# A change to a kernel

A Trainium2 kernel in raw Bass. Each change is traced through the code before it is run; then its result is given, and at the end why.

## The kernel

This version passes the check below. Parts that the changes do not touch are left out, as marked.

~~~python
from contextlib import ExitStack
import concourse.bass as bass
from concourse import mybir
F32 = mybir.dt.float32
F32R = mybir.dt.float32r
ALU = mybir.AluOpType
ACT = mybir.ActivationFunctionType
AX_X = mybir.AxisListType.X
P = 128
B, N = 8, 256
T = B * N
TILES = T // P
H, HD = 16, 8
E, I = 64, 64
PAIRS = E // 2
GROUPS = 4
GT = T // GROUPS
GTILES = GT // P
LT = 2 * GTILES
UNITS = H // 2
CHUNKS = H // 4
MT = N // P
UC = 2 * MT * N
VW = 32
VH = HD + 1
VB = H * VH + VW - VH + 1
# ... lines 27 to 34 left out
SCALE_B = HD ** -0.5
AHEAD = UNITS + 3
# ... lines 37 to 42 stand in the diff
        self.eng, self.sem, self.n = eng, sem, 0
    def do(self, ins):
        ins.then_inc(self.sem, 1)
        self.n += 1
    def sync(self):
        self.eng.wait_ge(self.sem, self.n)
def hybrid(nc, x, consts, wA, wB, bqk, brow, rwT, wexp, out):
    ctx = ExitStack()
    def sem(name):
        return ctx.enter_context(nc.semaphore(name))
    c_d = nc.dram_tensor("routing_coefficients", [E, T], F32, kind="Internal").ap()
    with ctx:
        def keep(name, shape, dt=F32):
            return ctx.enter_context(nc.sbuf_tensor(name, shape, dt))
        X = keep("X", [P, TILES, P])
        cst = keep("cst", [P, P])
        wa = keep("wa", [P, 4 * P])
        wo_b = keep("wo_b", [P, P])
# ... lines 61 to 63 left out
        eps_s = keep("eps_s", [P, 1])
        one_c = keep("one_c", [P, 1])
        stats = [keep(f"stats{g}", [P, GTILES, 6]) for g in range(GROUPS)]
        mv = [keep(f"mv{g}", [P, GTILES, 2]) for g in range(GROUPS)]
        std = [keep(f"std{g}", [P, GTILES]) for g in range(GROUPS)]
        rstd = [keep(f"rstd{g}", [P, GTILES]) for g in range(GROUPS)]
# ... lines 70 to 74 left out
        ident = cst[:, 0:P]
        vt = keep("vt", [P, TILES, VB])
        ps = ctx.enter_context(nc.psum_tensor("ps", [P, 8 * 512], F32))
        def bank(n, k=1):
            return ps[:, 512 * n:512 * (n + k)]
        with ExitStack() as att:
            def sb(name, shape, dt=F32):
                return att.enter_context(nc.sbuf_tensor(name, shape, dt))
# ... lines 83 to 120 left out
        with ExitStack() as late:
# ... lines 122 to 131 left out
            with ExitStack() as att_b:
                def sb_(name, shape, dt=F32):
                    return att_b.enter_context(nc.sbuf_tensor(name, shape, dt))
                b_qt = sb_("b_qt", [P, CHUNKS, T], F32R)
                b_kt = sb_("b_kt", [P, CHUNKS, T], F32R)
                q2 = [sb_(f"q2{k}", [P, CHUNKS, N], F32R) for k in range(2)]
# ... lines 138 to 141 left out
                with ExitStack() as pre_b:
# ... lines 143 to 148 left out
                    rope = [pb_(f"rope{k}", [P, GT]) for k in range(2)]
                    b_qh = [pb_(f"b_qh{g}", [P, GT], F32R) for g in range(2)]
# ... lines 151 to 158 stand in the diff
            with ExitStack() as ffn:
                def sb(name, shape, dt=F32):
                    return ffn.enter_context(nc.sbuf_tensor(name, shape, dt))
                xh = sb("xh", [P, T], F32R)
# ... lines 163 to 166 left out
                zr = sb("zr", [P, FF_TOK], F32R)
                sg = [sb(f"sg{s}", [P, FF_TOK]) for s in range(2)]
                cT = [sb(f"cT{g}", [E, GT]) for g in range(2)]
                cbc = [sb(f"cbc{s}", [P, T]) for s in range(4)]
# ... lines 171 to 178 stand in the diff
                    perm = sr("perm", [P, 2, P])
# ... lines 180 to 206 stand in the diff
        s_in = sem("late_inputs_loaded")
        s_bin = sem("b_inputs_loaded")
        s_out = sem("output_stored")
        s_phase = sem("phase_done")
        s_mark = sem("wait_carrier")
        s_eps = sem("eps_ready")
        s_blk = sem("blocks_ready")
        s_sel = sem("selectors_ready")
        s_wn = sem("natural_weights_ready")
# ... lines 216 to 235 left out
        s_outL = sem("selected_left_copied")
        s_outR = sem("selected_right_copied")
# ... lines 238 to 247 left out
        s_oP = sem("o_token_major_in_psum")
        s_on = sem("o_normalised")
        s_oT = sem("oT_in_psum")
        s_oTs = sem("oT_ready")
        s_wo = sem("projection_in_psum")
        s_ores = sem("attention_added")
        s_pbx = sem("projection_bias_added")
# ... lines 255 to 264 left out
        s_mx = sem("b_max_read")
        s_ms = sem("b_max_split_ready")
# ... lines 267 to 269 left out
        s_q2 = sem("b_shifted_q_ready")
        s_s2 = sem("b_shifted_in_psum")
        s_e = sem("b_weights_ready")
        s_bpv = sem("b_pv_in_psum")
        s_bev = sem("b_pv_copied")
        s_fstat = sem("f_stats_ready")
        s_fstd = sem("f_std_ready")
        s_foff = sem("f_offsets_ready")
        s_boff = sem("b_offsets_ready")
        s_fxn = sem("f_xn_ready")
        s_fxnT = sem("f_xnT_in_psum")
        s_fxT = sem("f_xT_ready")
        s_xh = sem("x_high_ready")
        s_xl = sem("x_low_ready")
        s_ch = sem("coefT_ready")
        s_lg = sem("logits_in_psum")
        s_sc = sem("scores_ready")
# ... lines 287 to 308 left out
        def meet(eng, n):
            eng.sem_inc(s_phase, 1)
            eng.wait_ge(s_phase, 5 * n)
        def lap(f, i, g):
            return GROUPS * f + 2 * i + g + 1
        def group(i, g, width=GT):
            return bass.ds(i * (2 * width) + g * width, width)
        def tok(s, m=0, n=N):
# ... lines 317 to 322 stand in the diff
        def _(sp):
            x_tiles = x.rearrange("b (m p) d -> p (b m) d", p=P)
            def load_x(g):
                tiles = slice(g * GTILES, (g + 1) * GTILES)
                sp.dma_start(X[:, tiles, :], x_tiles[:, tiles, :]).then_inc(s_x[g], 16)
# ... lines 328 to 387 left out
            sp.wait_ge(s_in, 16 * 4)
            sp.wait_ge(s_bin, 16 * 5)
            load_second(0)
            sp.sem_inc(s_phase, 1)
            first_coefs(0)
# ... lines 393 to 402 stand in the diff
            out_tiles = out.rearrange("b (m p) d -> p (b m) d", p=P)
            for c in range(FF_STEPS):
                sp.wait_ge(s_res, FF_STEPS + c + 1)
                tiles = slice(c * GTILES, (c + 1) * GTILES)
                sp.dma_start(out_tiles[:, tiles, :], X[:, tiles, :]).then_inc(s_out, 16)
            sp.wait_ge(s_out, 16 * FF_STEPS)
        @block.tensor
        def _(pe):
            def mm(o, l, r, start=True, stop=True, **kw):
                return pe.matmul(o, l, r, start=start, stop=stop, **kw)
            def rows(j):
                return slice(32 * j, 32 * (j + 1))
            SLOTS = (2, 4, 6, 0)
# ... lines 416 to 542 left out
            def pv(v, s, c, w, out, keys=range(MT)):
                for mt in keys:
                    for j in range(4):
                        h = 4 * c + j
                        col = (j * MT + mt) * N
                        last = mm(out[rows(j), :],
                                  v[:, MT * s + mt, h * VH:h * VH + VW], w[:, col:col + N],
                                  start=(mt == 0), stop=(mt == MT - 1), tile_position=(0, 32 * j))
                return last
# ... lines 552 to 575 left out
            def samples_a():
                diff(0)
                recip(0)
                for s in range(B):
                    for u in range(UNITS):
                        U = s * UNITS + u
# ... lines 582 to 680 left out
            def keep_busy(n, k):
# ... lines 682 to 700 stand in the diff
                    pe.wait_ge(s_q2, U // (UNITS // 2) + 1)
# ... lines 702 to 705 left out
                for i in range(2):
                    if scores and V >= 1:
                        pe.wait_ge(s_mx, 2 * (V - 1) + i + 1)
                    for half in range(MT):
# ... lines 710 to 713 left out
                        if shifted:
                            last = b_shifted_step(U, half, i)
                            if half == MT - 1 and i == 1:
                                last.then_inc(s_s2, 1)
            def b_max_transposed(s):
                pe.wait_ge(s_ms, s + 1)
                if s == 0:
# ... lines 721 to 726 stand in the diff
            def b_max_selected(s, half):
                if half == 0:
                    pe.wait_ge(s_mr, s + 1)
                else:
                    pe.wait_ge(s_q2, 2 * s + 1)
# ... lines 732 to 734 left out
            def b_max_step(V):
                s, at = (V - UNITS) // UNITS, (V - UNITS) % UNITS
                if V >= UNITS and at == 0:
                    b_max_transposed(s)
# ... lines 739 to 749 stand in the diff
                for V in range(2, AHEAD):
                    b_tiles(-1, V)
                    b_max_step(V)
                    if V >= AHEAD - 3:
                        keep_busy(2, 6)
                for U in range(B * UNITS + 3):
                    V = U + AHEAD
                    b_tiles(U, V)
                    if U >= 3:
# ... lines 759 to 810 stand in the diff
                pe.wait_ge(s_cf, 2 * f + i + 1)
                for g in range(2):
                    for j in range(GTILES):
                        last = pe.transpose(bank(2 * g + 1)[0:E, j * P:(j + 1) * P],
                                            coef[:, g * GTILES + j, :], ident)
                    last.then_inc(s_cT, 1)
            def gate_up(n, slot, chunk, first):
                cols = slice(chunk * FF_TOK, (chunk + 1) * FF_TOK)
                hi, lo = whi[slot], wlo[slot]
                for b, read, done in ((0, s_sg, s_g), (1, s_h1, s_u_)):
                    if not first:
                        pe.wait_ge(read, n - 1)
                    for k, (l, r) in enumerate(((hi, xh), (hi, xl), (lo, xh))):
                        last = mm(bank(4 + 2 * (chunk % 2) + b), l[:, b * P:(b + 1) * P], r[:, cols],
                                  start=(k == 0), stop=(k == 2))
                    last.then_inc(done, 1)
# ... lines 827 to 841 stand in the diff
                    rope_tables()
                    pe.wait_ge(s_natc, 1)
                pe.wait_ge(s_sc, lap(f, 1, 1))
                pe.wait_ge(s_xh, lap(f, 1, 1))
# ... lines 846 to 898 left out
            pe.sem_inc(s_phase, 1)
            experts(0)
# ... lines 901 to 907 stand in the diff
            pe.wait_ge(s_cT, 2 * GROUPS)
            pe.sem_inc(s_phase, 1)
            experts(1)
        @block.scalar
        def _(act):
            st = Steps(act, s_act)
            def norm_std(stage, g):
                act.wait_ge(s_stat, GROUPS * stage + g + 1)
                act.activation(std[g][:, :], mv[g][:, :, 1], ACT.Sqrt, bias=eps_s[:, 0:1]).then_inc(s_std, 1)
            SLOTS = (2, 4, 6, 0)
# ... lines 918 to 1058 left out
            def prepare_b():
# ... lines 1060 to 1066 left out
                for g in range(GROUPS):
# ... lines 1068 to 1074 left out
                    if g + 2 < GROUPS:
                        xT_b(g + 2)
# ... lines 1077 to 1086 stand in the diff
                        act.wait_ge(s_s2, U + 1)
                        if C >= CHUNKS:
                            act.wait_ge(s_bpv, C - CHUNKS + 1)
                        act.activation(wr[:, C % CHUNKS, U % 2 * UC:(U % 2 + 1) * UC], bank(2 + 2 * (U % 2), 2), ACT.Exp,
# ... lines 1091 to 1106 stand in the diff
                act.wait_ge(s_fstat, GROUPS * f + g + 1)
                act.activation(std[g][:, :], mv[g][:, :, 1], ACT.Sqrt, bias=eps_s[:, 0:1]).then_inc(s_fstd, 1)
            def f_norm_apply_group(f, g):
                act.wait_ge(s_foff, GROUPS * f + g + 1)
                for j in range(GTILES):
                    last = act.activation(f_xn[g][:, j, :], X[:, g * GTILES + j, :], ACT.Identity,
                                          bias=f_off[g][:, j:j + 1], scale=rstd[g][:, j:j + 1])
                last.then_inc(s_fxn, 1)
            def f_norm_apply(f, i):
                for g in (2 * i, 2 * i + 1):
                    f_norm_apply_group(f, g)
            def f_norm_copy_group(f, i, g):
                act.wait_ge(s_fxnT, lap(f, i, g))
                act.activation(f_xT[2 * i + g][:, :], bank(spare(f, i, g)), ACT.Copy).then_inc(s_fxT, 1)
                act.activation(xh[:, group(i, g)], bank(spare(f, i, g)), ACT.Copy).then_inc(s_xh, 1)
            def f_norm_copy(f, i):
                for g in range(2):
                    f_norm_copy_group(f, i, g)
# ... lines 1125 to 1132 stand in the diff
                    act.wait_ge(s_cst[g], 16 * (2 * f + i) + CR_SCR)
                    act.activation(cT[g][:, :], bank(2 * g + 1)[0:E, :], ACT.Copy).then_inc(s_ch, 1)
# ... lines 1135 to 1139 left out
            def f_norm_apply_first(f):
                act.wait_ge(s_foff, 3)
                for j in range(GTILES):
                    last = act.activation(f_xn[2][:, j, :], X[:, 2 * GTILES + j, :], ACT.Identity,
                                          bias=f_off[2][:, j:j + 1], scale=rstd[2][:, j:j + 1])
                last.then_inc(s_fxn, 1)
            def f_norm_apply_last(f):
                act.wait_ge(s_foff, 4)
                for j in range(GTILES):
                    last = act.activation(f_xn[3][:, j, :], X[:, 3 * GTILES + j, :], ACT.Identity,
                                          bias=f_off[3][:, j:j + 1], scale=rstd[3][:, j:j + 1])
                last.then_inc(s_fxn, 1)
            def prepare_f(f):
                if f == 0:
                    act.wait_ge(s_fxn, 2)
                    f_norm_apply_first(f)
                    scores(f, 0)
                    f_norm_std(f, 3)
# ... lines 1158 to 1172 stand in the diff
                for c in range(2):
                    silu((PAIRS + 1) * FF_STEPS * f + c, c, None)
# ... lines 1175 to 1207 left out
            act.sem_inc(s_phase, 1)
            experts(0)
# ... lines 1210 to 1216 stand in the diff
            act.wait_ge(s_phase, 5 * 4)
            act.wait_ge(s_ch, 2 * GROUPS + CR_GRP)
            act.sem_inc(s_phase, 1)
            experts(1)
        @block.gpsimd
        def _(pool):
            def natural(w):
                return w.rearrange("p (u g d) -> p g d u", g=2, d=HD)
# ... lines 1225 to 1288 left out
            def prepare_b():
# ... lines 1290 to 1301 left out
                pool.tensor_copy(to_m, of_m).then_inc(s_sel, 1)
            def samples_b():
                xb = X[:, :, :]
# ... lines 1305 to 1310 stand in the diff
                pool.tensor_copy(whi[slot][:, :], wraw[raw][:, :]).then_inc(s_whi, 1)
                pool.wait_ge(s_whi, n)
                pool.tensor_tensor(wlo[slot][:, :], wraw[raw][:, :], whi[slot][:, :],
# ... lines 1314 to 1323 left out
            def prepare_experts(f):
                pool.memset(zr[:, :].bitcast(F32), 0.0).then_inc(s_z, 1)
                split(0, 3, (PAIRS + 1) * f + 1, 16 * ((PAIRS // 2 + 1) * f + 1))
# ... lines 1327 to 1336 left out
            pool.sem_inc(s_phase, 1)
            experts(0)
            meet(pool, 3)
# ... lines 1340 to 1347 stand in the diff
        @block.vector
        def _(dve):
            st = Steps(dve, s_dve)
# ... lines 1351 to 1360 left out
            def norm_apply(g, to, done):
                for j in range(GTILES):
                    last = dve.tensor_scalar(to[:, j, :], X[:, g * GTILES + j, :], mv[g][:, j, 0:1],
                                             rstd[g][:, j:j + 1], ALU.subtract, ALU.mult)
                last.then_inc(done, 1)
# ... lines 1366 to 1374 left out
            SLOTS = (2, 4, 6, 0)
# ... lines 1376 to 1458 left out
            def route_bests(f, i):
                dve.wait_ge(s_sc, lap(f, i, 1))
                step(dve.tensor_tensor(sfc[:, :, :], sc[i][:, :, :],
                                       eb_s[:, :].unsqueeze(1).broadcast_to([P, LT, E]), ALU.add))
                v = by_group
                step(dve.tensor_tensor(top[0][:, :, :], v[:, :, 0:4], v[:, :, 4:8], ALU.max),
                     dve.tensor_tensor(second[0][:, :, :], v[:, :, 0:4], v[:, :, 4:8], ALU.min))
# ... lines 1466 to 1474 left out
            def route_masks(f, i):
                tiles(lambda j: dve.max(g8[:, j, :], gs[:, j, :]))
                tiles(lambda j: dve.match_replace(gr[:, j, :], g8[:, j, :], gs[:, j, :], -BIG))
                step(dve.tensor_scalar(gm[:, :, :], gr[:, :, 0:8], -BIG, None, ALU.is_equal))
# ... lines 1479 to 1494 left out
            def marks():
                st.do(dve.memset(gs[:, :, 8:12], BIG))
            def lows(f, i):
                for g in range(2):
                    dve.wait_ge(s_xh, lap(f, i, g))
                    dve.tensor_tensor(xl[:, group(i, g)], f_xT[2 * i + g][:, :], xh[:, group(i, g)],
                                      ALU.subtract).then_inc(s_xl, 1)
            def f_offset(f, g):
                dve.wait_ge(s_fstd, GROUPS * f + g + 1)
                st.do(dve.reciprocal(rstd[g][:, :], std[g][:, :]))
                st.sync()
                dve.scalar_tensor_tensor(f_off[g][:, :], mv[g][:, :, 0], -1.0, rstd[g][:, :],
                                         ALU.mult, ALU.mult).then_inc(s_foff, 1)
# ... lines 1508 to 1521 left out
            def rope_signs():
                first = ident.rearrange("p (h d) -> p h d", d=HD)[:, :, 0:HD // 2]
                st.do(dve.tensor_reduce(halves[:, :], first, AX_X, ALU.add))
                st.sync()
                st.do(dve.tensor_reduce(sgn[:, :], halves[:, :], AX_X, ALU.add))
# ... lines 1527 to 1546 stand in the diff
                    dve.wait_ge(s_D, U + 1)
                    if U % 2 == 0 and C >= XR:
                        dve.wait_ge(s_S, C - XR + 1)
                    at = slice(U % 2 * UC, (U % 2 + 1) * UC)
                    dve.tensor_scalar(xr[:, C % XR, at], bank(0, 2), 0.0, None, ALU.max).then_inc(s_N, 1)
                def ratio(U):
                    C = U // 2
                    at = slice(U % 2 * UC, (U % 2 + 1) * UC)
# ... lines 1555 to 1579 left out
                def transposed(s):
                    dve.wait_ge(s_oT, s + 1)
                    if s >= 1:
                        dve.wait_ge(s_wo, s)
                    dve.tensor_copy(oT[:, :], bank(6)[:, 0:N]).then_inc(s_oTs, 1)
                def residual(s):
                    dve.wait_ge(s_wo, s + 1)
                    xg = X[:, MT * s:MT * (s + 1), :]
                    dve.tensor_tensor(xg, xg, bank(7)[:, 0:N].rearrange("p (m d) -> p m d", d=P), ALU.add
                                      ).then_inc(s_ores, 1)
                for s in range(B):
                    for u in range(UNITS):
                        U = s * UNITS + u
# ... lines 1593 to 1680 left out
            def samples_b():
                def head_max(U):
                    c, j0 = U % UNITS // 2, 2 * (U % 2)
                    for i in range(2):
                        dve.wait_ge(s_s1, 2 * U + i + 1)
                        dve.tensor_reduce(mx[:, c, j0 + i, :], bank(i).rearrange("p (t m) -> p t m", t=MT),
                                          AX_X, ALU.max).then_inc(s_mx, 1)
                def max_split(s):
# ... lines 1689 to 1691 left out
                    rows = mtok[:, :, :].rearrange("p t (j x) -> p t j x", x=32)[:, :, :, 0:8]
                    rows = rows.rearrange("p t j (c e) -> p t j c e", e=2)
# ... lines 1694 to 1700 left out
                def max_rows(s):
                    dve.wait_ge(s_mT, s + 1)
                    if s >= 1:
                        dve.wait_ge(s_mq, 2 * s)
                    dve.tensor_copy(mxT[:, :], bank(7)[:, 0:N]).then_inc(s_mr, 1)
                def shift(s, half):
                    dve.wait_ge(s_mq, 2 * s + half + 1)
# ... lines 1708 to 1733 stand in the diff
                    if c >= 2:
                        dve.wait_ge(s_oT, B + c - 1)
# ... lines 1736 to 1768 stand in the diff
                dve.scalar_tensor_tensor(b_off[g][:, :], mv[g][:, :, 0], -1.0, rstd[g][:, :],
                                         ALU.mult, ALU.mult).then_inc(s_boff, 1)
# ... lines 1771 to 1806 left out
                def residual(c):
                    dve.wait_ge(s_yP, FF_STEPS * f + c + 1)
                    xg = X[:, c * GTILES:(c + 1) * GTILES, :]
                    dve.tensor_tensor(xg, xg, bank(4 + c).rearrange("p (t d) -> p t d", d=P),
                                      ALU.add).then_inc(s_res, 1)
# ... lines 1812 to 1835 left out
            dve.sem_inc(s_phase, 1)
# ... lines 1837 to 1843 stand in the diff
            dve.wait_ge(s_phase, 5 * 4)
            dve.wait_ge(s_cf, 4)
            dve.sem_inc(s_phase, 1)
            experts(1)
_OUTS = [((8, 256, 128), "float32")]
def _feature_order():
    import numpy as np
    g, d, u = (a.ravel() for a in np.meshgrid(np.arange(2), np.arange(HD), np.arange(UNITS), indexing="ij"))
    head = 2 * u + g
    return head * HD + d, head, d
def _constants():
# ... lines 1855 to 1857 left out
    _, head, d = _feature_order()
    c[np.arange(P), C_HS + head] = 1.0
    half = HD // 2
# ... lines 1861 to 1900 left out
    for i, (shape, dtype) in enumerate(_OUTS):
# ... lines 1902 to 1906 left out
~~~

## The check

Each version is built for the chip and then run in the instruction-level simulator with its race detector on. The run must end, and the outputs must be finite and agree with the reference within bounds. A version can fail by a data race, a semaphore race, a deadlock, NaN or inf, wrong values, a read of memory that it has not written, or a refusal by the build. The simulator fills memory that was never written with NaN and refuses most reads of bytes that still belong to an earlier tile. The race detector takes semaphore waits and drains, with what follows from them, as order. Queue order serves between TensorE's matmuls and transposes, except in the row-tile case below; on another engine it does not order a compute instruction's write after an earlier compute instruction's read, whatever the distance. It also counts as data races, when nothing orders them, two engines on one PSUM bank and 32-partition quadrant, reads included; two matmuls from different row tiles of one tiling mode into one bank and quadrant; and two Pool instructions in which different Q7 cores both read or both write the same 16 partitions, the cores being counted from each operand's start partition. A wait on an engine's compute instruction covers its earlier compute instructions. Most reads of SBUF or PSUM bytes last written under another tensor's name are refused, padding included.

## Change 1, to the kernel above

~~~diff
--- before.py
+++ after.py
@@ -37,6 +37,7 @@
 CR_GRP, CR_SCR = 2, 16
 CR_WS, CR_HL, CR_H, CR_YD = 1, 2, 5, 5
 ROUTE_SCALE = 2.5
+ROUTE_PAD = 7424
 C_ID, C_HS, C_ROT, C_COS, C_SIN, C_END = 0, 128, 144, 272, 784, 1296
 class Steps:
     def __init__(self, eng, sem):
@@ -151,8 +152,8 @@
                     b_ql = [pb_(f"b_ql{g}", [P, GT], F32R) for g in range(2)]
                     b_kh = [pb_(f"b_kh{g}", [P, GT], F32R) for g in range(2)]
                     b_kl = [pb_(f"b_kl{g}", [P, GT], F32R) for g in range(2)]
+                o_all = sb_("o_all", [P, CHUNKS, T])
                 wr = sb_("wr", [P, CHUNKS, 2 * UC])
-                o_all = sb_("o_all", [P, CHUNKS, T])
                 b_rden = [sb_(f"b_rden{g}", [P, H, 4]) for g in range(2)]
                 b_otok = [sb_(f"b_otok{g}", [P, 4, P]) for g in range(2)]
                 b_oT = [sb_(f"b_oT{g}", [P, 4 * P]) for g in range(2)]
@@ -171,8 +172,6 @@
                 with ExitStack() as rtr:
                     def sr(name, shape, dt=F32):
                         return rtr.enter_context(nc.sbuf_tensor(name, shape, dt))
-                    def two(name, shape, dt=F32):
-                        return [sr(f"{name}{g}", shape, dt) for g in range(2)]
                     rope_in = sr("rope_in", [P, 2 * GT])
                     w_in = sr("w_in", [P, 2 * P])
                     bqk_s = sr("bqk_s", [P, 2])
@@ -180,27 +179,28 @@
                     halves = sr("halves", [P, H])
                     f_xn = [sr(f"f_xn{g}", [P, GTILES, P]) for g in range(GROUPS)]
                     f_xT = [sr(f"f_xT{g}", [P, GT]) for g in range(GROUPS)]
-                    f_off = [sr(f"f_off{g}", [P, GTILES]) for g in range(GROUPS)]
-                    sc = two("sc", [P, LT, E])
-                    sfc = sr("sfc", [P, LT, E])
-                    top = [sr(f"top{k}", [P, LT * 8, w]) for k, w in enumerate((4, 2, 1))]
-                    second = [sr(f"second{k}", [P, LT * 8, w]) for k, w in enumerate((4, 2, 1))]
-                    lesser = [sr(f"lesser{k}", [P, LT * 8, w]) for k, w in enumerate((2, 1))]
-                    gs = sr("gs", [P, LT, 12])
-                    g8 = sr("g8", [P, LT, 8])
-                    gr = sr("gr", [P, LT, 12])
-                    gm = sr("gm", [P, LT, 8])
-                    mk = sr("mk", [P, LT, E])
-                    k8 = sr("k8", [P, LT, 8])
-                    mr = sr("mr", [P, LT, E])
-                    wsel = sr("wsel", [P, LT, E])
-                    wsum = sr("wsum", [P, LT])
-                    wrec = sr("wrec", [P, LT])
-                    coef = sr("coef", [P, LT, E])
+                    f_off = b_off
                 hf = [sb(f"hf{s}", [P, FF_PAIR]) for s in range(2)]
                 hh = [sb(f"hh{s}", [P, FF_PAIR], F32R) for s in range(4)]
                 hl = [sb(f"hl{s}", [P, FF_PAIR], F32R) for s in range(4)]
                 yT = sb("yT", [P, T])
+                sb("route_pad", [P, ROUTE_PAD])
+                sc = [sb(f"sc{g}", [P, LT, E]) for g in range(2)]
+                sfc = sb("sfc", [P, LT, E])
+                top = [sb(f"top{k}", [P, LT * 8, w]) for k, w in enumerate((4, 2, 1))]
+                second = [sb(f"second{k}", [P, LT * 8, w]) for k, w in enumerate((4, 2, 1))]
+                lesser = [sb(f"lesser{k}", [P, LT * 8, w]) for k, w in enumerate((2, 1))]
+                gs = sb("gs", [P, LT, 12])
+                g8 = sb("g8", [P, LT, 8])
+                gr = sb("gr", [P, LT, 12])
+                gm = sb("gm", [P, LT, 8])
+                mk = sb("mk", [P, LT, E])
+                k8 = sb("k8", [P, LT, 8])
+                mr = sb("mr", [P, LT, E])
+                wsel = sb("wsel", [P, LT, E])
+                wsum = sb("wsum", [P, LT])
+                wrec = sb("wrec", [P, LT])
+                coef = sb("coef", [P, LT, E])
         s_x = [sem(f"x_group_loaded{g}") for g in range(GROUPS)]
         s_id = sem("identity_loaded")
         s_wa = sem("a_weights_loaded")
@@ -317,6 +317,9 @@
             return slice(s * N + m, s * N + m + n)
         def side(g):
             return 3 * (g % 2)
+        def unit_b(U):
+            G = U // UNITS
+            return 4 * (G % 2) + U % UNITS // 2, G // 2, 2 * (U % 2)
         def gtok(g):
             return slice(g * GT, (g + 1) * GT)
         @block.sync
@@ -393,10 +396,13 @@
             sp.wait_ge(s_phase, 5 * 2)
             experts_phase(0)
             meet(sp, 3)
-            meet(sp, 4)
+            sp.sem_inc(s_phase, 1)
+            sp.wait_ge(s_q2, 2 * B)
             load_first(1)
             load_second(1)
             sp.sem_inc(s_phase, 1)
+            sp.wait_ge(s_s2, B * UNITS)
+            sp.wait_ge(s_oTs, B + CHUNKS)
             first_coefs(1)
             sp.wait_ge(s_phase, 5 * 5)
             experts_phase(1)
@@ -682,19 +688,22 @@
                 for _ in range(k):
                     mm(bank(n), sel[:, S_QH].rearrange("p c r -> p (c r)"), sel[:, :].rearrange("p s c r -> p (s c r)"))
             def b_score_step(U, nt, i):
-                s, c, j0 = U // UNITS, U % UNITS // 2, 2 * (U % 2)
+                s, c, j0 = unit_b(U)
                 return mm(bank(i)[:, nt * N:(nt + 1) * N], b_qt[rows(j0 + i), c, tok(s, nt * P, P)],
                           b_kt[rows(j0 + i), c, tok(s)], tile_position=(32 * (j0 + i), 0))
             def b_shifted_step(U, mt, i):
-                s, c, j0 = U // UNITS, U % UNITS // 2, 2 * (U % 2)
+                s, c, j0 = unit_b(U)
                 return mm(bank(2 + 2 * (U % 2) + i)[:, mt * N:(mt + 1) * N], b_kt[rows(j0 + i), c, tok(s, mt * P, P)],
-                          q2[s % 2][rows(j0 + i), c, :], tile_position=(32 * (j0 + i), 0))
+                          q2[U // UNITS % 2][rows(j0 + i), s % 4, :], tile_position=(32 * (j0 + i), 0))
             def b_tiles(U, V):
                 shifted, scores = 0 <= U < B * UNITS, V < B * UNITS
                 if V == 0:
                     pe.wait_ge(s_outL, 4 * GROUPS + 2)
                     pe.wait_ge(s_outR, 3 * GROUPS + 2)
-                if U == 0:
+                elif V == 4:
+                    pe.wait_ge(s_outL, 4 * GROUPS + 4)
+                    pe.wait_ge(s_outR, 3 * GROUPS + 4)
+                elif V == UNITS:
                     pe.wait_ge(s_outL, 6 * GROUPS)
                     pe.wait_ge(s_outR, 5 * GROUPS)
                 if shifted and U % (UNITS // 2) == 0:
@@ -721,6 +730,14 @@
                     pe.wait_ge(s_outR, 5 * GROUPS)
                 else:
                     pe.wait_ge(s_q2, 2 * s)
+                if s == 4:
+                    pe.wait_ge(s_on, B + 2)
+                elif s == 5:
+                    pe.wait_ge(s_ores, B + 1)
+                elif s == 6:
+                    pe.wait_ge(s_on, B + 4)
+                elif s == 7:
+                    pe.wait_ge(s_ores, B + 2)
                 for nt in range(MT):
                     last = pe.transpose(bank(7)[:, nt * P:(nt + 1) * P], mtok[:, nt, :].bitcast(F32), ident)
                 last.then_inc(s_mT, 1)
@@ -739,11 +756,11 @@
                 elif V >= UNITS and at in (1, 2):
                     b_max_selected(s, at - 1)
             def pv_b(C, half):
-                s, c = C // CHUNKS, C % CHUNKS
+                s, c, _ = unit_b(2 * C)
                 pe.wait_ge(s_e, 2 * (C + 1))
                 if C % 2 == 0 and half == 0 and C >= 2:
                     pe.wait_ge(s_bev, C // 2)
-                last = pv(vt, s, c, wr[:, C % CHUNKS, :], bank(6)[:, c % 2 * N:(c % 2 + 1) * N], (half,))
+                last = pv(vt, s, c, wr[:, C % CHUNKS, :], bank(6)[:, C % 2 * N:(C % 2 + 1) * N], (half,))
                 if half == MT - 1:
                     last.then_inc(s_bpv, 1)
             def samples_b():
@@ -759,52 +776,92 @@
                         pv_b((U - 3) // 2, (U - 3) % 2)
                     if V < (B + 1) * UNITS:
                         b_max_step(V)
-            def o_of_b():
-                def token_major(c, half):
-                    if half == 1:
-                        pe.wait_ge(s_on, B + 2 * c + 1)
-                    elif c >= 2:
-                        pe.wait_ge(s_ores, B + c - 1)
-                    for r in range(8):
-                        last = pe.transpose(bank(2 * (c % 2) + r // 4)[:, r % 4 * P:(r % 4 + 1) * P],
-                                            o_all[:, c, :].rearrange("p (l r) -> p r l", r=16)[:, 8 * half + r, :],
-                                            ident)
-                    last.then_inc(s_oP, 1)
-                def transposed(c):
+                    if V < B * UNITS:
+                        b_path_step(V)
+                    else:
+                        b_tail_step(U)
+            def token_major(c, half, n):
+                wanted = ident.rearrange("p (j x) -> p j x", x=32)[:, :, 0:VH]
+                for r in range(8):
+                    last = mm(bank(n)[:, r * 4 * VH:(r + 1) * 4 * VH].rearrange("p (j x) -> p j x", x=VH),
+                              o_all[:, c, :].rearrange("p (l r) -> p r l", r=16)[:, 8 * half + r, :], wanted)
+                last.then_inc(s_oP, 1)
+            def transposed(c, n):
+                for j in range(4):
+                    last = pe.transpose(bank(n)[:, j * P:(j + 1) * P], b_otok[c % 2][:, j, :], ident)
+                last.then_inc(s_oT, 1)
+            def projected(c, n):
+                pe.wait_ge(s_oTs, B + c + 1)
+                for j in range(4):
+                    last = mm(bank(n)[:, j * P:(j + 1) * P], b_oT[c % 2][:, j * P:(j + 1) * P], wo_b[:, :])
+                last.then_inc(s_wo, 1)
+            def b_path_step(V):
+                if V in (36, 52):
+                    c = (V - 36) // 16
+                    pe.wait_ge(s_bev, 4 * (c + 1))
+                    pe.wait_ge(s_q2, 2 * (V // UNITS))
+                    token_major(c, 0, 7)
+                elif V in (38, 54):
+                    c = (V - 38) // 16
+                    pe.wait_ge(s_on, B + 2 * c + 1)
+                    token_major(c, 1, 7)
+                elif V in (43, 59):
+                    c = (V - 43) // 16
+                    pe.wait_ge(s_q2, 2 * (V // UNITS))
                     pe.wait_ge(s_on, B + 2 * c + 2)
-                    for j in range(4):
-                        last = pe.transpose(bank(2 * (c % 2))[:, j * P:(j + 1) * P], b_otok[c % 2][:, j, :], ident)
-                    last.then_inc(s_oT, 1)
-                def projected(c):
-                    pe.wait_ge(s_oTs, B + c + 1)
-                    for j in range(4):
-                        last = mm(bank(2 * (c % 2) + 1)[:, j * P:(j + 1) * P], b_oT[c % 2][:, j * P:(j + 1) * P],
-                                  wo_b[:, :])
-                    last.then_inc(s_wo, 1)
+                    transposed(c, 7)
+                elif V in (45, 61):
+                    projected((V - 45) // 16, 7)
+            def b_tail_step(U):
+                if U == 53:
+                    pe.wait_ge(s_mx, 2 * B * UNITS - 1)
+                    f_transposed(1, 0, 0)
+                elif U == 55:
+                    pe.wait_ge(s_mx, 2 * B * UNITS)
+                    logits(1, 0, 0)
+                elif U == 56:
+                    f_transposed(1, 0, 1)
+                elif U == 57:
+                    pe.wait_ge(s_q2, 2 * B)
+                    pe.wait_ge(s_bev, 3 * CHUNKS)
+                    token_major(2, 0, 7)
+                elif U == 58:
+                    logits(1, 0, 1)
+                    token_major(2, 1, 0)
+                elif U == 60:
+                    pe.wait_ge(s_on, B + 6)
+                    transposed(2, 7)
+                elif U == 61:
+                    projected(2, 0)
+            def last_of_b():
                 pe.wait_ge(s_bev, 2 * B)
-                for c in range(CHUNKS):
-                    token_major(c, 0)
-                    if c >= 1:
-                        transposed(c - 1)
-                        projected(c - 1)
-                    token_major(c, 1)
-                f_transposed(1, 0, 0)
-                transposed(CHUNKS - 1)
-                f_transposed(1, 0, 1)
-                projected(CHUNKS - 1)
-                for g in range(2):
-                    logits(1, 0, g)
+                token_major(3, 0, 2)
+                token_major(3, 1, 3)
+                pe.wait_ge(s_on, B + 8)
+                transposed(3, 4)
+                projected(3, 5)
+                f_transposed(1, 1, 0)
+                pe.wait_ge(s_ores, B + 3)
+                logits(1, 1, 0)
+                f_transposed(1, 1, 1)
+                logits(1, 1, 1)
+            def normal_bank(f, i, g):
+                return spare(f, i, g) if f == 0 else (0, 0, 7, 6)[2 * i + g]
+            def logit_bank(f, i, g):
+                at = bank(spare(f, i, g) + 1) if f == 0 else bank(1 - i)[:, g * GTILES * E:(g + 1) * GTILES * E]
+                return at[:, 0:GTILES * E]
             def spare(f, i, g):
                 return 4 * (i if f == 0 else 1 - i) + 2 * g
             def f_transposed(f, i, g):
                 pe.wait_ge(s_fxn, lap(f, i, g))
                 for j in range(GTILES):
-                    last = pe.transpose(bank(spare(f, i, g))[:, j * P:(j + 1) * P], f_xn[2 * i + g][:, j, :], ident)
+                    last = pe.transpose(bank(normal_bank(f, i, g))[:, j * P:(j + 1) * P], f_xn[2 * i + g][:, j, :],
+                                        ident)
                 last.then_inc(s_fxnT, 1)
             def logits(f, i, g):
                 pe.wait_ge(s_fxT, lap(f, i, g))
                 for j in range(GTILES):
-                    last = mm(bank(spare(f, i, g) + 1)[:, j * E:(j + 1) * E], f_xT[2 * i + g][:, j * P:(j + 1) * P],
+                    last = mm(logit_bank(f, i, g)[:, j * E:(j + 1) * E], f_xT[2 * i + g][:, j * P:(j + 1) * P],
                               rw_s[:, :])
                 last.then_inc(s_lg, 1)
             def coefs_transposed(f, i):
@@ -827,15 +884,13 @@
             def prepare_f(f):
                 if f == 0:
                     pe.wait_ge(s_oTs, B)
+                    for g in range(2):
+                        f_transposed(f, 1, g)
+                    pe.wait_ge(s_ores, B)
+                    for g in range(2):
+                        logits(f, 1, g)
                 else:
                     pe.wait_ge(s_ores, B + CHUNKS)
-                for g in range(2):
-                    f_transposed(f, 1, g)
-                if f == 0:
-                    pe.wait_ge(s_ores, B)
-                for g in range(2):
-                    logits(f, 1, g)
-                if f == 1:
                     pe.wait_ge(s_sc, lap(f, 1, 1))
                 coefs_transposed(f, 0)
                 if f == 0:
@@ -901,7 +956,7 @@
             meet(pe, 3)
             prepare_b()
             samples_b()
-            o_of_b()
+            last_of_b()
             pe.sem_inc(s_phase, 1)
             prepare_f(1)
             pe.wait_ge(s_phase, 5 * 4)
@@ -1077,10 +1132,10 @@
                     select_k_b(g)
             def samples_b():
                 def copy_out(n):
-                    s, c = n // 2, n % 2 * 2
+                    s, c, _ = unit_b(4 * n)
                     act.wait_ge(s_bpv, 2 * (n + 1))
-                    act.activation(o_all[:, c:c + 2, tok(s)], bank(6).rearrange("p (c n) -> p c n", c=2), ACT.Copy
-                                   ).then_inc(s_bev, 1)
+                    act.activation(o_all[:, c, tok(s, 0, 2 * N)], bank(6), ACT.Copy).then_inc(s_bev, 1)
+                act.preload_act_table_set("natural_log_exp_and_others")
                 for U in range(B * UNITS + 3):
                     C = U // 2
                     if U < B * UNITS:
@@ -1091,16 +1146,46 @@
                                        scale=SCALE_B).then_inc(s_e, 1)
                     if U >= 6 and U % 4 == 2:
                         copy_out((U - 6) // 4)
-            def o_of_b():
-                for c in range(CHUNKS):
-                    act.wait_ge(s_oT, B + c + 1)
-                    act.activation(b_oT[c % 2][:, :], bank(2 * (c % 2)), ACT.Copy).then_inc(s_oTs, 1)
-                    if c == 1:
-                        f_norm_std(1, 0)
-                    elif c == 2:
-                        f_norm_apply_group(1, 0)
-                        f_norm_std(1, 1)
-                        f_norm_copy_group(1, 0, 0)
+                    if U in (32, 48):
+                        o_transposed_b((U - 32) // 16, 7)
+                    elif U == 42:
+                        f_norm_rstd(0)
+                    elif U == 53:
+                        f_norm_rstd(1)
+                    elif U == 59:
+                        scores(1, 0)
+                        act.preload_act_table_set("natural_log_exp_and_others")
+                    elif U == 60:
+                        o_transposed_b(2, 7)
+                    elif U == B * UNITS:
+                        f_norm_rstd(2)
+            def o_transposed_b(c, n):
+                act.wait_ge(s_oT, B + c + 1)
+                act.activation(b_oT[c % 2][:, :], bank(n), ACT.Copy).then_inc(s_oTs, 1)
+            def f_norm_rstd(g):
+                act.wait_ge(s_fstat, GROUPS + g + 1)
+                st.do(act.activation(std[g][:, :], mv[g][:, :, 1], ACT.Ln, bias=eps_s[:, 0:1]))
+                st.sync()
+                act.activation(rstd[g][:, :], std[g][:, :], ACT.Exp, scale=-0.5).then_inc(s_fstd, 1)
+            def f_high(g):
+                act.activation(xh[:, gtok(g)], f_xT[g][:, :], ACT.Copy).then_inc(s_xh, 1)
+            def last_of_b():
+                act.wait_ge(s_fxT, GROUPS + 2)
+                f_high(0)
+                f_high(1)
+                o_transposed_b(3, 4)
+                act.wait_ge(s_fxnT, GROUPS + 3)
+                act.activation(f_xT[2][:, :], bank(7), ACT.Copy).then_inc(s_fxT, 1)
+                f_norm_rstd(3)
+                act.wait_ge(s_fxT, GROUPS + 3)
+                f_high(2)
+                f_norm_apply_group(1, 3)
+                act.preload_act_table_set("sigmoid_and_others")
+                act.wait_ge(s_fxnT, 2 * GROUPS)
+                act.activation(f_xT[3][:, :], bank(6), ACT.Copy).then_inc(s_fxT, 1)
+                scores(1, 1)
+                act.wait_ge(s_fxT, 2 * GROUPS)
+                f_high(3)
             def spare(f, i, g):
                 return 4 * (i if f == 0 else 1 - i) + 2 * g
             def f_norm_std(f, g):
@@ -1125,8 +1210,9 @@
             def scores(f, i):
                 for g in range(2):
                     act.wait_ge(s_lg, lap(f, i, g))
+                    at = bank(spare(f, i, g) + 1) if f == 0 else bank(1 - i)[:, g * GTILES * E:(g + 1) * GTILES * E]
                     act.activation(sc[i][:, g * GTILES:(g + 1) * GTILES, :].rearrange("p t e -> p (t e)"),
-                                   bank(spare(f, i, g) + 1)[:, 0:GTILES * E], ACT.Sigmoid).then_inc(s_sc, 1)
+                                   at[:, 0:GTILES * E], ACT.Sigmoid).then_inc(s_sc, 1)
             def coef_copies(f, i):
                 for g in range(2):
                     act.wait_ge(s_cT, lap(f, i, g))
@@ -1158,15 +1244,7 @@
                     f_norm_apply_last(f)
                     act.wait_ge(s_xh, 2)
                     f_norm_copy(f, 1)
-                else:
-                    f_norm_copy_group(f, 0, 1)
-                    for g in range(2, GROUPS):
-                        f_norm_std(f, g)
-                    scores(f, 0)
-                    act.wait_ge(s_fxn, GROUPS + 2)
-                    f_norm_apply(f, 1)
-                    f_norm_copy(f, 1)
-                scores(f, 1)
+                    scores(f, 1)
                 coef_copies(f, 0)
                 if f == 0:
                     rope_tables()
@@ -1210,7 +1288,7 @@
             act.sem_inc(s_phase, 1)
             prepare_b()
             samples_b()
-            o_of_b()
+            last_of_b()
             act.wait_ge(s_oTs, B + CHUNKS)
             act.sem_inc(s_phase, 1)
             prepare_f(1)
@@ -1305,6 +1383,17 @@
                 pool.wait_ge(s_q2, 4)
                 pool.tensor_tensor(xb, xb, pb_s[:, :].unsqueeze(1).broadcast_to([P, TILES, P]), ALU.add
                                    ).then_inc(s_pbx, 1)
+                for g in range(3):
+                    f_norm_apply_b(g)
+                    if g == 1:
+                        pool.wait_ge(s_q2, 2 * B)
+                        prepare_experts(1)
+            def f_norm_apply_b(g):
+                pool.wait_ge(s_foff, GROUPS + g + 1)
+                for j in range(GTILES):
+                    last = pool.tensor_scalar(f_xn[g][:, j, :], X[:, g * GTILES + j, :], rstd[g][:, j:j + 1],
+                                              f_off[g][:, j:j + 1], ALU.mult, ALU.add)
+                last.then_inc(s_fxn, 1)
             def split(raw, slot, n, loaded):
                 pool.wait_ge(s_wl[raw], loaded)
                 pool.sem_inc(s_mark, 1)
@@ -1340,8 +1429,7 @@
             prepare_b()
             samples_b()
             pool.wait_ge(s_pbx, 1)
-            meet(pool, 4)
-            prepare_experts(1)
+            pool.sem_inc(s_phase, 1)
             pool.wait_ge(s_ws, PAIRS + 2 + CR_WS)
             pool.sem_inc(s_phase, 1)
             experts(1)
@@ -1527,20 +1615,15 @@
                 st.sync()
                 dve.tensor_scalar(sgn[:, :], sgn[:, :], -2.0, 1.0, ALU.mult, ALU.add).then_inc(s_sgn, 1)
             def prepare_f(f):
-                if f == 1:
-                    marks()
-                    for g in range(2, GROUPS):
-                        f_offset(f, g)
-                    lows(f, 0)
-                    route_bests(f, 0)
-                    route_groups(f, 0)
-                    route_masks(f, 0)
                 route_experts(f, 0)
-                lows(f, 1)
+                if f == 0:
+                    lows(f, 1)
                 route_bests(f, 1)
                 route_groups(f, 1)
                 route_masks(f, 1)
                 route_experts(f, 1)
+                if f == 1:
+                    lows(f, 1)
             def samples_a():
                 def clamp(U):
                     C = U // 2
@@ -1708,26 +1791,13 @@
                     if s >= 2:
                         dve.wait_ge(s_s2, UNITS * (s - 1))
                     cs = slice(2 * half, 2 * half + 2)
+                    first, chunk, _ = unit_b(UNITS * s + 4 * half)
                     dve.tensor_tensor(q2[s % 2][:, cs, :], bank(7).rearrange("p (c n) -> p c n", c=2),
-                                      b_qt[:, cs, tok(s)], ALU.add).then_inc(s_q2, 1)
-                dve.wait_ge(s_sel, 3)
-                for V in range((B + 1) * UNITS):
-                    if UNITS <= V < B * UNITS and V % UNITS == 0:
-                        dve.wait_ge(s_ms, V // UNITS)
-                    if V < B * UNITS:
-                        head_max(V)
-                    s, at = V // UNITS - 1, V % UNITS
-                    if at == UNITS - 1 and V < B * UNITS:
-                        max_split(s + 1)
-                    elif at == 0 and s >= 0:
-                        max_rows(s)
-                    elif at in (1, 2) and s >= 0:
-                        shift(s, at - 1)
-            def o_of_b():
-                def normalise(c, half):
-                    n = 2 * c + half
-                    dve.wait_ge(s_oP, B + n + 1)
-                    raw = bank(2 * (c % 2), 2).rearrange("p (r j x) -> p r j x", r=8, x=32)
+                                      b_qt[:, chunk, tok(first, 0, 2 * N)].rearrange("p (c n) -> p c n", c=2),
+                                      ALU.add).then_inc(s_q2, 1)
+                def normalise(c, half, n):
+                    dve.wait_ge(s_oP, B + 2 * c + half + 1)
+                    raw = bank(n)[:, 0:32 * VH].rearrange("p (r j x) -> p r j x", r=8, x=VH)
                     den = b_rden[c % 2][:, 8 * half:8 * half + 8, :]
                     st.do(dve.reciprocal(den, raw[:, :, :, HD]))
                     st.sync()
@@ -1736,33 +1806,67 @@
                     dve.tensor_tensor(b_otok[c % 2][:, :, :].rearrange("p j (r d) -> p r j d", d=HD)
                                       [:, 8 * half:8 * half + 8, :, :], raw[:, :, :, 0:HD],
                                       den.unsqueeze(3).broadcast_to([P, 8, 4, HD]), ALU.mult).then_inc(s_on, 1)
-                def residual(c):
+                def residual(c, n):
                     dve.wait_ge(s_wo, B + c + 1)
                     xg = X[:, 4 * c:4 * (c + 1), :]
-                    dve.tensor_tensor(xg, xg, bank(2 * (c % 2) + 1).rearrange("p (t d) -> p t d", d=P), ALU.add
+                    dve.tensor_tensor(xg, xg, bank(n).rearrange("p (t d) -> p t d", d=P), ALU.add
                                       ).then_inc(s_ores, 1)
-                dve.wait_ge(s_pbx, 1)
                 def stats_of(g):
                     dve.wait_ge(s_ores, B + g + 1)
                     norm_stats(0, g, s_fstat)
-                for c in range(CHUNKS):
-                    normalise(c, 0)
-                    if c == 2:
+                def offset(g):
+                    dve.wait_ge(s_fstd, GROUPS + g + 1)
+                    dve.scalar_tensor_tensor(f_off[g][:, :], mv[g][:, :, 0], -1.0, rstd[g][:, :],
+                                             ALU.mult, ALU.mult).then_inc(s_foff, 1)
+                def copy_xT(g, n):
+                    dve.wait_ge(s_fxnT, GROUPS + g + 1)
+                    dve.tensor_copy(f_xT[g][:, :], bank(n)).then_inc(s_fxT, 1)
+                dve.wait_ge(s_sel, 3)
+                for V in range(B * UNITS):
+                    if UNITS <= V and V % UNITS == 0:
+                        dve.wait_ge(s_ms, V // UNITS)
+                    head_max(V)
+                    s, at = V // UNITS - 1, V % UNITS
+                    if at == UNITS - 1:
+                        max_split(s + 1)
+                    elif at == 0 and s >= 0:
+                        max_rows(s)
+                    elif at in (1, 2) and s >= 0:
+                        shift(s, at - 1)
+                    if V in (37, 53):
+                        normalise((V - 37) // 16, 0, 7)
+                    elif V in (39, 55):
+                        normalise((V - 39) // 16, 1, 7)
+                    elif V in (46, 62):
+                        if V == 46:
+                            dve.wait_ge(s_pbx, 1)
+                        residual((V - 46) // 16, 7)
+                    elif V == 51:
                         stats_of(0)
-                    elif c == 3:
-                        stats_of(1)
-                    if c >= 1:
-                        residual(c - 1)
-                    normalise(c, 1)
-                    if c == 2:
-                        f_offset(1, 0)
-                f_offset(1, 1)
-                dve.wait_ge(s_fxn, GROUPS + 1)
-                dve.wait_ge(s_foff, GROUPS + 2)
-                norm_apply(1, f_xn[1], s_fxn)
+                    elif V == 56:
+                        offset(0)
+                max_rows(B - 1)
+                stats_of(1)
+                copy_xT(0, 0)
+                shift(B - 1, 0)
+                offset(1)
+                shift(B - 1, 1)
+                copy_xT(1, 0)
+                normalise(2, 0, 7)
+                normalise(2, 1, 0)
+                marks()
+                residual(2, 0)
                 stats_of(2)
-                residual(CHUNKS - 1)
+                route_bests(1, 0)
+                route_groups(1, 0)
+                offset(2)
+                normalise(3, 0, 2)
+                normalise(3, 1, 3)
+                route_masks(1, 0)
+                residual(3, 5)
                 stats_of(3)
+                lows(1, 0)
+                offset(3)
             def b_offset(g):
                 norm_scale(1, g)
                 st.sync()
@@ -1837,7 +1941,6 @@
             experts(0)
             prepare_b()
             samples_b()
-            o_of_b()
             dve.wait_ge(s_ores, B + CHUNKS)
             dve.sem_inc(s_phase, 1)
             prepare_f(1)
~~~

### Trace

1. Hunks in order.
- `ROUTE_PAD = 7424`: a spacer, 29,696 B per partition.
- `o_all` now precedes `wr`; both are 32,768 B.
- `two` goes. `f_off = b_off`. `sc` to `coef` move from `rtr` to `ffn`, behind `route_pad`.
- `unit_b(U)`: returns sample, chunk, j0.
- Sync: `meet(sp, 4)` is split; new waits on `s_q2`, `s_s2`, `s_oTs`.
- PE: unit order by chunk; `s_outL`/`s_outR` waits at V 0, 4, 8; bank 7 waits for s = 4..7; `pv_b`; `token_major` as a matmul; `b_path_step`, `b_tail_step`, `last_of_b`; `normal_bank`, `logit_bank`; shorter `prepare_f(1)`.
- ACT: `copy_out`, table preloads, `f_norm_rstd`, `f_high`, `last_of_b`, `scores` reading new banks.
- Pool: `f_norm_apply_b`, with `prepare_experts(1)` moved into `samples_b`; `meet(pool, 4)` becomes a bare increment.
- DVE: `prepare_f`, `shift` and `samples_b` rewritten; `o_of_b` removed.

2. Index map. U=0 gives sample 0, chunk 0; U=8 gives sample 4, chunk 0; U=16 gives sample 0, chunk 1; U=63 gives sample 7, chunk 3, j0=2. `shift(s, half)` writes local slots 2·half and 2·half+1 from `unit_b(8s+4·half)`, and `b_shifted_step` reads `q2[U // UNITS % 2]` at `s % 4`, which is U%8//2. These agree. `copy_out(n)` uses `unit_b(4n)`: n=0..3 fill chunk 0 for samples 0,2,4,6 with two samples each. So `s_bev >= 4*(c+1)` means that chunk c is complete.

3. Is `token_major` legal? The stationary operand is 128 strided tokens of `o_all`; the moving one is 4×9 identity columns. Eight outputs of 36 columns make 288 fp32, inside one bank. `normalise` reads `0:32 * VH` = 288 columns as (r, j, 9). The shapes agree.

4. Does bank 7 keep one user at a time? At V=36 PE waits `s_q2` 8, the end of `shift(3,1)`, and writes. DVE reads at V=37. V=38 waits `s_on` B+1. V=40 (s=4) waits `s_on` B+2. V=43 waits `s_q2` 10. ACT copies at U=32, and V=45 waits `s_oTs` B+1. DVE adds at V=46, and V=48 (s=5) waits `s_ores` B+1. The second round, 52 to 61, closes the same way through s=6 and s=7.

5. Do these waits form a cycle? At U=42 ACT waits `s_fstat` 5, from DVE V=51, which needs PE V=51, that is U=40. PE there needs only exponentials below 42. DVE V=56 then waits `s_fstd` 5, while PE V=56 is U=45. ACT has passed U=42 by then, so it progresses.

6. Memory reuse. Pool's first `f_xn[0]` write follows `offset(0)` at DVE V=56, after `normalise(1, 1, 7)` at V=55 has waited for PE's last read of `o_all` chunk 1. `load_first(1)` and `prepare_experts(1)` follow `s_q2` 16, after the last read of `b_qt`. `first_coefs(1)` follows `s_s2` 64, after the last read of `b_kt`. Exact addresses depend on left-out lines 138 to 141 and 163 to 166, so the overlap of `f_xn` and of `route_pad`'s end with `att_b` cannot be summed.

7. First half of the tail. U=53: `s_mx` 127 frees bank 0 for `f_transposed(1,0,0)`; DVE copies it and raises `s_fxT` to 5. U=55: `s_mx` 128 frees bank 1, and `logits(1,0,0)` writes columns 0:256. U=56 reuses bank 0 after PE saw `s_fxT` 5. U=58: `logits(1,0,1)` writes columns 256:512 of bank 1, after `s_fxT` 6.

8. Can ACT read bank 1 for g=0 while PE writes its second half? `scores(1, 0)` waits only `s_lg` 5 for g=0. But it is issued at U=59, behind the exponential's `act.wait_ge(s_s2, U + 1)`, value 60. PE raises that in `b_tiles` at U=59, after the U=58 logits, and a wait on an engine's compute instruction covers its earlier compute instructions. It closes on that line.

9. Rest of bank 0. `token_major(2, 1, 0)` follows `s_fxT` 6 in the logits. `projected(2, 0)` follows `s_on` B+6. `logits(1,1,0)` into bank 0 follows `s_ores` B+3, after `residual(2, 0)`. Ordered.

10. Counters with two producers. `s_fxT`: DVE makes 5 and 6; ACT makes 7 and 8, after its own `act.wait_ge(s_fxT, GROUPS + 2)`. `s_fxn`: Pool makes 5 to 7; ACT makes 8 after `s_fxnT` 7, which follows PE's wait on `s_fxn` 7. Neither count can be met by the wrong increment.

11. Second half, i=1. `logit_bank(1, 1, g)` is `bank(1 - i)`, bank 0, with g=0 in columns 0:256 and g=1 in 256:512. PE in `last_of_b` runs `logits(1, 1, 0)`, which raises `s_lg` to 7, then `f_transposed(1, 1, 1)` into bank 6, then `logits(1, 1, 1)`, behind `pe.wait_ge(s_fxT, lap(f, i, g))`, value 4+2+1+1 = 8.
ACT runs `act.activation(f_xT[3][:, :], bank(6), ACT.Copy).then_inc(s_fxT, 1)`, which makes 8, and directly after it `scores(1, 1)`.

12. Does anything separate ACT's g=0 read from PE's g=1 writes, as in step 8? The g=0 pass waits `s_lg` lap(1,1,0) = 7, already true. No `s_s2` wait stands here, nor any wait on `s_lg` 8 before the g=0 read of bank 0, columns 0:256. In the other direction PE waits only for the `f_xT[3]` copy, which precedes that read. The copy's completion therefore releases PE into bank 0, columns 256:512, on all four quadrants, while ACT's next instruction reads the same bank and quadrants. The `s_lg` 8 wait comes only for g=1.
The Trainium skill's PSUM page says that a TensorE write and a ScalarE read of one bank and quadrant collide even at disjoint columns, and that hardware does not arbitrate. The check counts this pair as a data race.

13. Could the f=0 route hide it? For f=0 each g has its own bank, `spare(f, i, g) + 1`, so the g-by-g wait sufficed there. Packing both g into one bank loses that separation, and only the i=0 use has a covering wait.

14. Remaining places. `f_norm_rstd(3)` waits `s_fstat` 8, from `residual(3, 5)`, which needs `s_wo` B+4 from `projected(3, 5)`, which needs ACT's `o_transposed_b(3, 4)`, placed earlier in ACT's program. `lows(1, 0)` gets `s_xh` 5 and 6 from `f_high`. No cycle appears, so the run reaches the end of B. The build side rests on unseen sizes and on `preload_act_table_set`; nothing printed refuses them.

15. Forecast. The unordered pair is certain from the wait graph: ACT's `scores(1, 1)` read at g=0 against PE's `logits(1, 1, 1)`, both on bank 0. The unseen memory layout is a lesser risk. The run is expected to fail with a data race, a PSUM bank conflict.

Verdict before the run: it fails with a data race (chance of passing: 5 in 100).

### Result

The version failed with a data race.

~~~text
PsumBankConflict: PSUM bank conflict (core 0): PE WRITE(ps) and the earlier Activation READ(ps) both use PSUM bank 0, partitions 0-31, and nothing orders them: the earlier instruction is Activation instruction #539 and engine PE is only synchronized with Activation instructions through #538.
Prior Instruction I-5076 : ACT Activation wait:S[logits_in_psum]>=7 out=[dt.float32@sc1_set:[[512, 128], [1, 256]]] in=[dt.float32@ps_set:[[4096, 128], [1, 256]], 0, 1, 0] func=ActivationFunctionType.Sigmoid  update:S[scores_ready]++1
Current Instruction I-3792 :  PE Matmult wait:S[f_xT_ready]>=8 out=[dt.float32@ps_set+256:[[4096, 128], [1, 64]]] in=[dt.float32@rw_s_set:[[64, 128], [1, 64]], dt.float32@f_xT3_set:[[512, 128], [1, 128]]] start_tensor_calc=True stop_tensor_calc=True tile_size=(128, 128) tile_position=(0, 0) 
~~~

## Trying a fix

Steps 11 and 12 found this fault. The message's Sigmoid I-5076, waiting `logits_in_psum` 7, is the g=0 read of `scores(1, 1)`; Matmult I-3792, waiting `f_xT_ready` 8, is the g=1 write of `logits(1, 1, 1)` into bank 0, at `ps_set+256`.

~~~diff
--- before.py
+++ after.py
@@ -1210,5 +1210,5 @@
             def scores(f, i):
                 for g in range(2):
-                    act.wait_ge(s_lg, lap(f, i, g))
+                    act.wait_ge(s_lg, lap(f, i, g if f == 0 else 1))
                     at = bank(spare(f, i, g) + 1) if f == 0 else bank(1 - i)[:, g * GTILES * E:(g + 1) * GTILES * E]
                     act.activation(sc[i][:, g * GTILES:(g + 1) * GTILES, :].rearrange("p t e -> p (t e)"),
~~~

For f=1 the first read now waits for `s_lg` 8 in the second half and 6 in the first, so both groups of logits precede any read of their shared bank. No cycle arises: `logits(1, 1, 1)` needs only the `f_xT[3]` copy, which ACT issues before `scores(1, 1)`, and 6 is already reached at U=59. The remaining risk is a later fault in `prepare_f(1)` or the unseen memory overlaps, which the first report may have hidden. Chance of passing: 77 in 100.

The patched version failed with a semaphore race.

~~~text
SemaphoreRace: DVE (I-7445) waits for semaphore $109 phase_done >= 20, which can be met by SP (I-269) (incremented it to 17), Pool (I-5506) (incremented it to 18) and also by Pool (I-5506) (incremented it to 18), Pool (I-5508) (incremented it to 19), Activation (I-5082) (incremented it to 22): on hardware the wait may pass after either.
~~~

### A second try, on top of the first

The first fault is gone, and this one that it hid now shows. DVE I-7445 waits `phase_done` for 20, meant as four increments from each of five engines. `meet(sp, 4)` and `meet(pool, 4)` each ended in that same wait, but change 1 left a bare `sem_inc` in their place. SP and Pool can therefore give their fifth increments before PE, Activation and DVE have given their fourth. The total before the barrier is then 15 + 2 + 2 + 3 = 22, the value at which Activation I-5082 arrives; Pool I-5506 and I-5508 bring 18 and 19, likely its fourth and fifth. A repair can put both fifth increments behind all the fourth ones. The early loads and the Pool expert preparation stand before those increments and can stay early.

~~~diff
--- before.py
+++ after.py
@@ -401,4 +401,5 @@
             load_first(1)
             load_second(1)
+            sp.wait_ge(s_phase, 5 * 4)
             sp.sem_inc(s_phase, 1)
             sp.wait_ge(s_s2, B * UNITS)
@@ -1430,5 +1431,5 @@
             samples_b()
             pool.wait_ge(s_pbx, 1)
-            pool.sem_inc(s_phase, 1)
+            meet(pool, 4)
             pool.wait_ge(s_ws, PAIRS + 2 + CR_WS)
             pool.sem_inc(s_phase, 1)
~~~

Every fifth increment now follows a wait for 20, so only the five fourth increments can meet that wait. SP issues both loads first and Pool finishes `prepare_experts(1)` first; the fourth increments of PE, Activation and DVE need neither fifth one nor `first_coefs(1)`, which serves the later `prepare_f(1)`. No cycle is visible. What remains is a third fault in the experts phase or in counters on left-out lines. Chance of passing: 80 in 100.

The patched version passed the check.

The run confirms that the first patch with the second passes; it was not run on a chip. The patch cures both faults. It gives up the overlap of the g=0 Sigmoid with `logits(1, 1, 1)`, and `first_coefs(1)` now waits for all fourth increments. The SP and Pool edits were not run apart, so neither is proven alone. That Pool's two increments are its fourth and fifth was marked as likely.

## Why change 1 failed

The check's rule decides the first fault: two engines on one bank and 32-partition quadrant need an order, reads included. The Trainium skill's PSUM page states the same. Before the change one bank per g, `spare(f, i, g) + 1`, protected the `scores` lines.

A chip can be hit as well: that page measured TensorE-write against ScalarE-read collisions, disjoint columns included, ending in status 1004, the reader mostly getting wrong data. Whether the two overlap in a given run depends on timing (not run).

The second fault falls under the rule for a wait for at least a count. An increment that the wait did not count is safe when it is ordered after the wait, or after the increments that the wait counted; ordered after neither, it races if the wait can be met with it in place of a counted one. The fifth increments of SP and Pool were ordered after neither until they stood behind a wait for 20. With two late increments each from SP and Pool and the fourth ones of PE and DVE, the count is 15 + 2 + 2 + 2 = 21, so DVE's wait could be met without the fourth increment of Activation. What an early pass would harm on a chip rests on left-out lines.

The trace in hindsight. The forecast was right. Steps 11 and 12 decided it and hold. Step 6 and the build remark in step 14 rested on left-out sizes; the build is settled by the first message, and the layout, which the patches leave unchanged, by the pass of the patched version.

Step 10 omitted `s_phase`, and step 14 looked at the end of B for cycles only. Step 1 had noted that `meet(sp, 4)` was split and that `meet(pool, 4)` became a bare increment, but no later step counted what the waits for 20 could then accept. The run after the first patch showed that semaphore race.

To carry over. When two results that had a PSUM bank each are packed into one, check that each read is ordered against every matmul into that bank and quadrant, separately for each loop index: either the read waits for the matmul, as in the patch, or the matmul waits for the read. A wait that covers one use, as `s_s2` did for i=0, may be absent for the other. When a barrier is cut down to its increment, recount which increments every remaining wait on that semaphore can accept.
